# A change to a kernel

A Trainium2 kernel in raw Bass for eight cores. Each change is traced through the code before it is run; then its result is given, and at the end why.

## The inputs

From the reference program:

~~~python
kernel_name = 'mk_prb_d1_jaxref_r4_0fa56d'
~~~

The reference program's inputs, by name, type and shape, before any split over the cores:

~~~text
L0_attn_hidden_states: float32 [1, 2048, 512]
L0_attn_Wq: float32 [512, 512]
L0_attn_Wk: float32 [512, 512]
L0_attn_Wv: float32 [512, 512]
L0_attn_Wo: float32 [512, 512]
L0_attn_Wg1: float32 [16, 512]
L0_attn_Wg2: float32 [512, 16]
L0_attn_o_norm_weight: float32 [16]
L0_ffn_A: float32 [8, 64, 512]
L0_ffn_B: float32 [8, 512, 64]
L0_ffn_Wr: float32 [8, 512]
L0_ffn_br: float32 [8]
~~~

## The kernel

This version passes the check below. Parts that the changes do not touch are left out, as marked.

~~~python
from contextlib import ExitStack
import numpy as np
import concourse.bass as bass
from concourse import mybir
CORES = 8
P = 128
S = 2048
D = 512
NH = 32
HD = 16
HH = HD // 2
CH = 64
NCH = S // CH
# ... lines 14 to 16 left out
KT = D // P
ST = S // P
# ... lines 19 to 21 left out
QT = NQ // P
# ... lines 23 to 28 left out
HB = 4
NHB = NH // HB
# ... lines 31 to 43 left out
AX = mybir.AxisListType
# ... lines 45 to 48 left out
NP_ = len(RUN0)
# ... lines 50 to 96 left out
def wait(eng, sem, value):
    if value > 0:
        eng.wait_ge(sem, value)
def merge_after(h):
    if h in (NH - HB, NH):
        return h // HB - 1
    if HB < h < NH - HB and h % HB == 2:
        return h // HB - 1
    return None
assert [merge_after(_h) for _h in range(NH + 1) if merge_after(_h) is not None] == list(range(NHB))
def gates_at(h):
    bt = (h + 7) // HB
    return bt if (h + 7) % HB == 0 and 2 <= bt < NHB else None
S1_USES = []
for _h in range(NH):
    for _n in range(NP_):
        if _n == 2 and _h >= 2 and gates_at(_h - 2) is not None:
            S1_USES.append(("gates", gates_at(_h - 2)))
        S1_USES.append((_h, _n))
def s1_at(h, n):
    return S1_USES.index((h, n))
MISC_USES = [("low rank", 0), ("km turned", 0), ("km ordered", 0), ("logits", 0), ("km turned", 1), ("km ordered", 1), ("gates", 0), ("gates", 1), ("masks", 0),
             ("max", 0)]
for _h in range(NH + 1):
    if 1 <= _h + 1 < NH:
        MISC_USES.append(("max", _h + 1))
    if merge_after(_h) is not None:
        MISC_USES.append(("merge", merge_after(_h)))
def misc_at(what, i):
    return MISC_USES.index((what, i))
def masks_at(h):
    return misc_at("masks", 0) if h < HB else misc_at("max", h - 2)
def rows_of(h):
    return (h, h + 2) if h and HB <= h + 2 < NH else (h,)
def build(nc, x, xt, xq, wqkv, wlr, wg2, wo, wa, wb, onorm, br, rope, ropeq, krows, cbias, fut, perm, identf, identb, tri,
# ... lines 132 to 134 left out
    m_parts = nc.dram_tensor("m_parts", (NH, HD, NPART, NCH), BF16, kind="Internal").ap()
# ... lines 136 to 138 left out
    with ExitStack() as ctx:
# ... lines 140 to 161 left out
        cbias_sb = sb("cbias_sb", [P, QT, NCH], F32)
        fut_sb = sb("fut_sb", [P, QT, NCH], BF16)
        pick_sb = sb("pick_sb", [P, QT, NP_], F32)
        lr = sb("lr", [P, NQ], F32)
        vall = sb("vall", [P, NH * ST * VW], F32)
        v4 = vall[:].rearrange("p (h t w) -> p h t w", h=NH, t=ST)
        kstack = sb("kstack", [P, RING, S], BF16)
        qstack = sb("qstack", [P, NH, NQ], BF16)
        mstack = sb("mstack", [P, NH, NCH], BF16)
        maskq = sb("maskq", [P, NH, QT, NCH], BF16)
# ... lines 172 to 179 left out
        mean_sb = maskq[:].rearrange("p h t c -> p (h t c)").bitcast(F32)[:, 0:P]
# ... lines 181 to 200 left out
        ksum = sb("ksum", [P, 4, NCH], F32)
        kmT = cs[:, 0].rearrange("p k c -> p (k c)")[:, 0:4 * P]
        kmean = sb("kmean", [P, 4, NCH], F32)
        kmp = sb("kmp", [P, 4, NPART, NCH], BF16)
        perm_sb = sb("perm_sb", [P, NCH], F32)
# ... lines 206 to 213 left out
        GW = NCH + TOPK
# ... lines 215 to 217 left out
        mxp = carve("B", 2 * NP_).rearrange("p (s k) -> p s k", s=2)
        mxs = carve("B", QT * NP_).rearrange("p (t k) -> p t k", t=QT)
# ... lines 220 to 224 left out
        wo_sb = carve("B", KT * D).rearrange("p (k n) -> p k n", k=KT)
        xres = carve("B", QT * D).rearrange("p (t d) -> p t d", t=QT)
# ... lines 227 to 229 left out
        esum = carve("B", QT * D).rearrange("p (t d) -> p t d", t=QT)
        hm = stage[:, 0:KT, :]
        late = qstack[:].rearrange("p h c -> p (h c)").bitcast(F32)
        sq_at = [sq_first[:, NQ * i:NQ * (i + 1)] for i in range(NHB // 2)] + [late[:, NQ * i:NQ * (i + 1)] for i in range(NHB // 2)]
# ... lines 234 to 241 left out
        woh, wol = wh[:, 1], wl[:, 1]
# ... lines 243 to 262 left out
        ld_res = sem("ld_res")
        ld_b = sem("ld_b")
# ... lines 265 to 286 left out
        v_done = sem("v_done")
# ... lines 288 to 295 left out
        misc_done = sem("misc_done")
# ... lines 297 to 301 left out
        s1_read = sem("s1_read")
        mx_step = sem("mx_step")
        mx_ready = sem("mx_ready")
# ... lines 305 to 319 left out
        e_read = sem("e_read")
        res_ready = sem("res_ready")
# ... lines 322 to 338 left out
        wo_high = sem("wo_high")
        wo_split = sem("wo_split")
# ... lines 341 to 353 left out
        def lowest(ops, eng, v):
            wd = unit_width(v)
            eng.wait_ge(mid_done, v + 1)
            wait(eng, lo_done, v)
            ops.tensor_tensor(parts[:, v % 4, :, 2, 0:wd], rot[:, v % 4, :, 0:wd], parts[:, v % 4, :, 1, 0:wd],
                              ALU.subtract).then_inc(lo_done, 1)
        def residual(ops, eng, v):
# ... lines 361 to 363 left out
            wait(eng, ks_done, sum(1 for i in UNITS[:v + 1] if i[0]))
            wait(eng, res_done, v)
            ops.tensor_tensor(rot[:, v % 4, :, 0:wd], rot[:, v % 4, :, 0:wd], parts[:, v % 4, :, 0, 0:wd],
                              ALU.subtract).then_inc(res_done, 1)
        def masked(ops, eng, bt):
            eng.wait_ge(tk_step, 3 * bt + 3)
            mq = maskq[:, HB * bt:HB * bt + HB, :, :]
            ops.tensor_scalar(mq, ghit[:, :, :, 0:NCH], HIT, MASK, ALU.is_lt, ALU.mult).then_inc(mk_step, 1)
            eng.wait_ge(mk_step, bt + 1)
            ops.tensor_tensor(mq, mq, fut_sb[:].unsqueeze(1).broadcast_to((P, HB, QT, NCH)), ALU.add).then_inc(mask_ready, 1)
        @block.sync
        def _(sp):
# ... lines 376 to 396 left out
            sp.dma_start(perm_sb[0:NCH, :], perm).then_inc(ld_small, 16)
# ... lines 398 to 403 left out
            for dst, src in ((idb[:], identb), (tri_sb[:], tri), (own_sb[:], own), (cbias_sb[:], cbias),
                             (fut_sb[:], fut), (pick_sb[:], pick)):
# ... lines 406 to 408 left out
            def load_parts(dst, src, done):
                for a, (r0, r1) in enumerate(PART_ROWS):
                    n = (r1 - r0) // HD
                    sp.dma_start(dst[r0:r1], src[a].unsqueeze(1).broadcast_to((HD, n) + tuple(src.shape[2:]))).then_inc(done, 16)
# ... lines 413 to 461 left out
            sp.dma_start(kstack[KR:P, :, :], krows.unsqueeze(1).broadcast_to((NCH, RING, S))).then_inc(ld_rows, 16)
# ... lines 463 to 479 left out
            sp.wait_ge(misc_done, misc_at("km ordered", 1) + 1)
            sp.wait_ge(b_init, 1)
            sp.dma_start(xres, xqr).then_inc(ld_res, 16)
            for dst, src in ((sel_sb, sel), (means_sb, means), (onorm_sb, onorm), (wo_sb, wo)):
                sp.dma_start(dst, src).then_inc(ld_b, 16)
# ... lines 485 to 492 left out
        def _(pe):
# ... lines 494 to 505 left out
            def spread(n):
# ... lines 507 to 509 left out
                wait(pe, v_read, (0, 4, 8, 8)[n])
                wait(pe, folded, n)
                for t in range(4):
                    mm = pe.matmul(ps[:, ROW_BANK, t * P:(t + 1) * P], rstd[:, n, t:t + 1].broadcast_to((P, P)), idf[:],
# ... lines 514 to 522 left out
            def project_first(u):
                for k in range(KT):
                    pe.wait_ge(wl_done, k + 1)
                    pe.wait_ge(x_split, k + 1)
                    for half in range(2):
                        m = 2 * UNITS[u][1] + half
                        for a, b in ((wh, xh), (wl, xh), (wh, xl)):
                            mm = pe.matmul(pbank(u, half), a[:, 0, k, m * P:(m + 1) * P], b[:, 0, k, :],
                                           start=(k == 0 and a is wh and b is xh), stop=(k == KT - 1 and b is xl))
                mm.then_inc(proj_done, 1)
            def project_keys(u, half):
                w, g, n = UNITS[u]
                m = 2 * g + half
                if half == 0:
                    wait(pe, proj_read, u - 1)
                for k in range(KT):
# ... lines 539 to 541 left out
                    for a, b in ((wh, xh), (wl, xh), (wh, xl)):
                        mm = pe.matmul(pbank(u, half), a[:, 0, k, m * P:(m + 1) * P], b[:, n % 2, k, :],
                                       start=(k == 0 and a is wh and b is xh), stop=(k == KT - 1 and b is xl))
                if half == 1:
                    mm.then_inc(proj_done, 1)
            def project_queries(u):
                pe.wait_ge(ld_wq, 16)
                pe.wait_ge(xnq_ready, 1)
                wait(pe, proj_read, u - 1)
# ... lines 551 to 556 left out
            def v_tile(t):
# ... lines 558 to 564 left out
                wait(pe, v_read, t + 1 - len(V_BANKS))
                for k in range(KT):
                    for a, b in ((xh, wh), (xh, wl), (xl, wh)):
                        mm = pe.matmul(ps[:, V_BANKS[t % len(V_BANKS)], :], a[:, n % 2, k, at:at + P], b[:, 1, k, :],
                                       start=(k == 0 and a is xh and b is wh), stop=(k == KT - 1 and a is xl))
                mm.then_inc(v_done, 1)
            def misc_free(what, i):
                wait(pe, misc_read, misc_at(what, i))
            def low_rank():
# ... lines 574 to 576 left out
                mm.then_inc(misc_done, 1)
            def turn_logits():
# ... lines 579 to 581 left out
                mm.then_inc(misc_done, 1)
            def gate_products(dst, bt):
                for r in range(HB):
                    for t in range(QT):
                        h, at = HB * bt + r, (QT * r + t) * NCH
                        mm = pe.matmul(dst[:, at:at + NCH], qstack[0:KR, h, t * P:(t + 1) * P], mstack[0:KR, h, :],
                                       start=True, stop=True)
                return mm
            def first_gates(bt):
                misc_free("gates", bt)
                pe.wait_ge(ld_m[0], 96)
                gate_products(MISC, bt).then_inc(misc_done, 1)
            def gates(bt):
                i = s1_at("gates", bt)
                wait(pe, s1_read, i - 1)
                if bt == NHB // 2:
# ... lines 598 to 600 left out
            def first_masks():
                pe.wait_ge(mask_ready, 1)
                misc_free("masks", 0)
                for h in range(HB):
                    for t in range(QT):
                        at = (QT * h + t) * P
                        mm = pe.transpose(MISCB[KR:P, at:at + P], maskq[:, h, t, :], idb[:], tile_position=(0, KR))
                mm.then_inc(misc_done, 1)
            def max_rows(h):
                heads = rows_of(h)
                pe.wait_ge(mask_ready, heads[-1] // HB + 1)
                pe.wait_ge(mx_ready, h + 1)
                misc_free("max", h)
                for n, i in enumerate(heads):
                    for t in range(QT):
                        at = (QT * n + t) * P
                        mm = pe.transpose(MISCB[KR:P, at:at + P], maskq[:, i, t, :], idb[:], tile_position=(0, KR))
                mm.then_inc(misc_done, 1)
            def merge(bt):
# ... lines 620 to 624 left out
                mm.then_inc(misc_done, 1)
            def piece(h, n):
                i = s1_at(h, n)
                wait(pe, s1_read, i - 1)
                if n == 0:
                    pe.wait_ge(misc_read, masks_at(h) + 1)
                    pe.wait_ge(ld_stack[h % RING], 48 * (h // RING + 1))
                    if h == 0:
                        pe.wait_ge(ld_rows, 16)
                for quad in range(4):
                    q, r = (RUN0, RUN1)[quad // 2][n]
                    at, o = 32 * quad, S1[i % 2][32 * quad:32 * quad + 32, :]
                    key, q0 = KEYS[q][0] + BW * r, Q_AT[q] + 32 * (quad % 2)
                    mm = pe.matmul(o, qstack[0:P - 1, h, q0:q0 + 32], kstack[0:P - 1, h % RING, key:key + BW],
                                   start=True, stop=(r > 0), tile_position=(0, at))
                for quad in range(4):
                    at, o = 32 * quad, S1[i % 2][32 * quad:32 * quad + 32, :]
                    if (RUN0, RUN1)[quad // 2][n][1] == 0:
                        mm = pe.matmul(o[:, 0:CH], idb[:, at:at + 32], tri_sb[:], start=False, stop=True, tile_position=(0, at))
                mm.then_inc(s1_done, 1)
            def scores(h, g):
                i = NG * h + g
                wait(pe, exp_done, i - 1)
                if i == 1:
                    pe.wait_ge(e_read, QT)
# ... lines 650 to 663 left out
            def values(h, g):
                i = NG * h + g
                pe.wait_ge(exp_done, i + 1)
                if g == 0:
                    wait(pe, pv_read, h)
# ... lines 669 to 673 left out
            def turn_means(g):
                pe.wait_ge(ks_done, key_sums_before(UNITS.index((1, g, NB - 1)) + 1))
                misc_free("km turned", g)
                for i in range(2 * g, 2 * g + 2):
                    mm = pe.transpose(MISC[0:NCH, i * P:(i + 1) * P], ksum[:, i, :], idf[:])
                mm.then_inc(misc_done, 1)
            def order_means(g):
                misc_free("km ordered", g)
                for i in range(2 * g, 2 * g + 2):
                    mm = pe.matmul(MISC[:, i * NCH:(i + 1) * NCH], kmT[0:NCH, i * P:(i + 1) * P], perm_sb[0:NCH, :],
                                   start=True, stop=True)
                mm.then_inc(misc_done, 1)
# ... lines 686 to 739 left out
            def expert(t):
# ... lines 741 to 743 left out
                for k in range(KT):
                    if t == 0:
                        pe.wait_ge(wa_split, k + 1)
                    for a, b in ((xnh, wah), (xnh, wal), (xnl, wah)):
                        mm = pe.matmul(ps[:, 2 + t, :], a[:, k, t * P:(t + 1) * P], b[:, k, :],
                                       start=(k == 0 and a is xnh and b is wah), stop=(k == KT - 1 and a is xnl))
# ... lines 750 to 764 left out
            expert(1)
            pe.wait_ge(v_read, ST)
            piece(0, 0)
            turn_hidden(0)
            piece(0, 1)
            piece(0, 2)
            turn_hidden(1)
            piece(0, 3)
            expert_output(0, 0)
            piece(0, 4)
            expert_output(0, 1)
            piece(1, 0)
            expert_output(0, 2)
            expert_output(0, 3)
            max_rows(0)
            piece(1, 1)
            expert_output(1, 0)
            piece(1, 2)
            expert_output(1, 1)
            piece(1, 3)
            expert_output(1, 2)
            piece(1, 4)
            expert_output(1, 3)
            def wide_at(j):
                b, at = ((0, 0), (0, NQ), (1, 0), (4, 0))[j]
                return ps[:, b, at:at + NQ]
            def mean_squares(batches):
                pe.wait_ge(s1_read, len(S1_USES))
                pe.wait_ge(sq_done, max(batches) + 1)
                for bt in batches:
                    r = 32 * (bt // 2)
                    mm = pe.matmul(ps[r:r + 32, 1, 0:NQ], means_sb[:, bt % 2, :], sq_at[bt], start=(bt % 2 == 0),
                                   stop=(bt % 2 == 1), tile_position=(0, r))
                mm.then_inc(ms_done, 1)
            def turn_squares():
                pe.wait_ge(ms_read, 1)
                rows = 32 * (KT - 1)
                for t in range(QT):
                    mm = pe.transpose(ps[:, 1, NQ + t * P:NQ + t * P + rows], ms_sb[0:rows, t * P:(t + 1) * P],
                                      idf[0:rows, 0:rows])
                mm.then_inc(ms_turned, 1)
            def last_mean_squares(e):
                pe.wait_ge(sq_done, NHB - 1 + e)
                if e == 0:
                    pe.wait_ge(exp_done, NG * NH)
                for t in range(QT):
                    mm = pe.matmul(ps[:, 2 + t, 0:2 * HB], sq_at[NHB - 2 + e][:, t * P:(t + 1) * P], means_sb[:, e, 0:2 * HB],
                                   start=(e == 0), stop=(e == 1))
                if e:
                    mm.then_inc(ms_done, 1)
            def widen(j):
                pe.wait_ge(norm_done, 1 if j < KT - 1 else 2)
                for t in range(QT):
                    mm = pe.transpose(wide_at(j)[:, t * P:(t + 1) * P],
                                      wide[:, t, P * j:P * j + P], idf[:])
# ... lines 820 to 826 stand in the diff
                else:
                    pe.wait_ge(last_split, 1)
                for a, b in ((zh, woh), (zh, wol), (zl, woh)):
                    mm = pe.matmul(ps[:, t, :], a[:, j, t * P:(t + 1) * P], b[:, j, :], start=(j == 0 and a is zh and b is woh),
                                   stop=(j == KT - 1 and a is zl))
                if j == KT - 1:
                    mm.then_inc(o_done, 1)
            for h in range(NH + 1):
                if h < NH:
                    scores(h, 0)
                if h + 2 < NH:
                    piece(h + 2, 0)
                if h >= 1:
                    values(h - 1, 1)
                if h + 2 < NH:
                    piece(h + 2, 1)
                if h >= 1:
                    values(h - 1, 2)
                if h == NH - 2:
                    mean_squares([0, 2, 4, 1, 3, 5])
                if h == NH:
                    last_mean_squares(0)
                if gates_at(h) is not None:
                    gates(gates_at(h))
                if h < NH:
                    scores(h, 1)
                    scores(h, 2)
                if h == NH - 2:
                    turn_squares()
                if h + 2 < NH:
                    piece(h + 2, 2)
                if h + 1 < NH:
                    max_rows(h + 1)
                if h + 2 < NH:
                    piece(h + 2, 3)
                if h == NH - 1:
                    for j in range(KT - 1):
                        widen(j)
                if h < NH:
                    values(h, 0)
                if h + 2 < NH:
                    piece(h + 2, 4)
                if merge_after(h) is not None:
                    merge(merge_after(h))
                if h == HB - 1:
                    pe.wait_ge(ld_b, 16 * 4)
            output(0, 0)
            last_mean_squares(1)
            output(0, 1)
            output(1, 0)
            widen(KT - 1)
            output(1, 1)
            for j in range(2, KT):
                for t in range(QT):
                    output(j, t)
        @block.scalar
        def _(act):
# ... lines 884 to 886 left out
            def token_high(b, k):
# ... lines 888 to 891 left out
                if b > 1 and k == 0:
                    act.wait_ge(v_done, 4 * (b - 1))
# ... lines 894 to 903 left out
            def v_copy(t):
# ... lines 905 to 908 left out
                act.wait_ge(v_done, t + 1)
# ... lines 910 to 962 left out
            act.wait_ge(misc_done, misc_at("low rank", 0) + 1)
            nc.scalar.copy(lr[0:24, :], MISC[0:24, 0:NQ]).then_inc(misc_read, 1)
            def turned_means(g):
                act.wait_ge(misc_done, misc_at("km turned", g) + 1)
                nc.scalar.copy(kmT[0:NCH, 2 * g * P:(2 * g + 2) * P], MISC[0:NCH, 2 * g * P:(2 * g + 2) * P]).then_inc(misc_read, 1)
# ... lines 968 to 989 left out
            for t in range(12, ST):
                v_copy(t)
            def first_mask_rows():
                act.wait_ge(misc_done, misc_at("masks", 0) + 1)
                nc.scalar.copy(qstack[KR:P, 0:HB, :].rearrange("p h c -> p (h c)"), MISCB[KR:P, :]).then_inc(misc_read, 1)
            def max_rows(h):
                act.wait_ge(misc_done, misc_at("max", h) + 1)
# ... lines 997 to 1002 left out
            def expert_sums(t):
                act.wait_ge(e_done, t + 1)
                nc.scalar.copy(esum[:, t, :], ps[:, 4 + t, :]).then_inc(e_read, 1)
# ... lines 1006 to 1013 left out
            def exponential(h, g):
                i = NG * h + g
                act.wait_ge(s2_done, i + 1)
                wait(act, pv_done, i - PROBS + 1)
                nc.scalar.activation(prob[:, i % PROBS, 0:WIDTH[g]], s2_pair(i)[:, 0:WIDTH[g]], ACT.Exp,
                                     scale=float(HD) ** -0.5).then_inc(exp_done, 1)
            def evacuate(h):
                act.wait_ge(pv_done, NG * (h + 1))
                if h >= 2 * HB:
                    act.wait_ge(misc_done, misc_at("merge", h // HB - 2) + 1)
                nc.scalar.copy(stage[:, h % (2 * HB), :], PV).then_inc(pv_read, 1)
            def merged_rows(bt):
                act.wait_ge(misc_done, misc_at("merge", bt) + 1)
                nc.scalar.activation(sq_at[bt], MISC[:, 0:NQ], ACT.Square).then_inc(sq_done, 1)
                if bt == NHB - 1:
                    return
                wait(act, u_done, bt - 1)
# ... lines 1031 to 1035 left out
            for h in range(NH + 1):
                if h < NH:
                    exponential(h, 0)
                if h and merge_after(h - 1) is not None:
                    merged_rows(merge_after(h - 1))
# ... lines 1041 to 1050 left out
            merged_rows(NHB - 1)
# ... lines 1052 to 1055 left out
        def _(dve):
            def centre(k):
                dve.wait_ge(w_mean, 1)
                nc.vector.tensor_tensor(raw[:, 0, k, :], raw[:, 0, k, :], ps[:, W_MEAN[0], :], ALU.subtract).then_inc(w_centred, 1)
            def centre_pair(i):
                dve.wait_ge(w_mean, 2)
                nc.vector.tensor_tensor(raw[:, 1, 2 * i:2 * i + 2, :], raw[:, 1, 2 * i:2 * i + 2, :],
                                        ps[:, W_MEAN[1], :].unsqueeze(1).broadcast_to((P, 2, D)), ALU.subtract).then_inc(w_centred, 1)
            def statistics(n):
# ... lines 1065 to 1073 left out
                nc.vector.tensor_scalar(rstd[:, n, :], mv[:, :, 1], LN_EPS, None, ALU.add).then_inc(ln_step, 1)
# ... lines 1075 to 1077 left out
            def normalise_queries():
                dve.wait_ge(ln_inv, 1)
                for t in range(QT):
                    cp = nc.vector.tensor_scalar(x_sb[:, t, :], x_sb[:, t, :], mv[:, t, 0:1], rstd[:, 0, t:t + 1],
                                                 ALU.subtract, ALU.mult)
                cp.then_inc(xq_ready, 1)
            def fold(n):
                dve.wait_ge(ld_rope[n % 2], 16 * (n // 2 + 1))
                dve.wait_ge(spread_done, n + 1)
                nc.vector.tensor_tensor(cs[:, n % 2], cs[:, n % 2], ps[:, ROW_BANK, :].unsqueeze(1).broadcast_to((P, 2, BW)),
                                        ALU.mult).then_inc(folded, 1)
            def route():
# ... lines 1090 to 1092 left out
                dve.wait_ge(misc_done, misc_at("logits", 0) + 1)
                nc.vector.tensor_tensor(
                    lg[:, :, 0:NE], MISC[:, 0:48].rearrange("p (t r) -> p t r", t=QT)[:, :, 16:16 + NE],
                    br_sb.unsqueeze(1).broadcast_to((P, QT, NE)), ALU.add).then_inc(misc_read, 1)
                dve.wait_ge(misc_read, misc_at("logits", 0) + 1)
                nc.vector.tensor_reduce(lmax8[:, :, 0:1], lg[:, :, 0:NE], AX.X, ALU.max).then_inc(rt_step, 1)
# ... lines 1099 to 1102 left out
                nc.vector.tensor_tensor(lexp, lg[:, :, 0:NE], lmax8[:, :, 0:1].broadcast_to((P, QT, NE)),
                                        ALU.subtract).then_inc(rt_step, 1)
            def route_weight():
                dve.wait_ge(rt_exp, 1)
                nc.vector.tensor_reduce(lsum, lexp, AX.X, ALU.add).then_inc(rt_step, 1)
# ... lines 1108 to 1112 left out
                nc.vector.scalar_tensor_tensor(out=ew[:], in0=lghit[:, :, 0:NE], scalar=HIT,
                                               in1=lsum.unsqueeze(2).broadcast_to((P, QT, NE)),
                                               op0=ALU.is_equal, op1=ALU.mult).then_inc(rt_step, 1)
            def weight_low(k):
                dve.wait_ge(wh_done, k + 1)
                nc.vector.tensor_tensor(wl[:, 0, k, :], raw[:, 0, k, :], wh[:, 0, k, :].bitcast(F32), ALU.subtract).then_inc(wl_done, 1)
            def token_low(b, k):
                n = KT * b + k
                dve.wait_ge(xh_done, n + 1)
                nc.vector.tensor_tensor(xl[:, b % 2, k, :], xt_of(b)[:, k, :], xh[:, b % 2, k, :].bitcast(F32),
                                        ALU.subtract).then_inc(x_split, 1)
            def rotate(u):
# ... lines 1125 to 1131 left out
                wait(dve, rot_done, u - 1)
# ... lines 1133 to 1140 left out
            def key_sums(v):
                w, g, n = UNITS[v]
                dve.wait_ge(rot_done, v + 1)
                nc.vector.tensor_reduce(ksum[:, 2 * g:2 * g + 2, 8 * n:8 * n + 8],
                                        rot[:, v % 4].rearrange("p a (c k) -> p a c k", k=CH), AX.X,
                                        ALU.add).then_inc(ks_done, 1)
# ... lines 1147 to 1189 left out
            rotate(8)
            def split_means(g):
                at = misc_at("km ordered", g)
                dve.wait_ge(misc_done, at + 1)
                here = slice(2 * g, 2 * g + 2)
                sums = MISC[:, 2 * g * NCH:(2 * g + 2) * NCH].rearrange("p (i c) -> p i c", i=2)
                nc.vector.tensor_scalar(kmp[:, here, 0, :], sums, 1.0 / CH, None, ALU.mult).then_inc(km_step, 1)
                dve.wait_ge(km_step, 4 * g + 1)
                nc.vector.scalar_tensor_tensor(out=kmean[:, here, :], in0=sums, scalar=1.0 / CH, in1=kmp[:, here, 0, :],
                                               op0=ALU.mult, op1=ALU.subtract).then_inc(km_step, 1)
                nc.vector.scalar_tensor_tensor(out=kmp[:, here, 1, :], in0=sums, scalar=1.0 / CH, in1=kmp[:, here, 0, :],
                                               op0=ALU.mult, op1=ALU.subtract).then_inc(misc_read, 1)
                dve.wait_ge(km_step, 4 * g + 2)
                dve.wait_ge(misc_read, at + 1)
                nc.vector.tensor_tensor(kmp[:, here, 2, :], kmean[:, here, :], kmp[:, here, 1, :], ALU.subtract).then_inc(km_step, 2)
            rotate(9)
            split_means(0)
            key_sums(8)
            route()
            residual(nc.vector, dve, NU - 1)
            split_means(1)
            lowest(nc.vector, dve, NU - 1)
            route_weight()
            dve.wait_ge(xn_high, 1)
            nc.vector.tensor_tensor(xnl, xnq[:], xnh.bitcast(F32), ALU.subtract).then_inc(xn_split, 1)
            nc.vector.memset(gate[:, :, :, NCH:GW], SENT)
            dve.wait_ge(ld_const, 16 * 6)
            def biased(bt):
                if bt < 2:
                    i, done, read, src = misc_at("gates", bt), misc_done, misc_read, MISC
                else:
                    i, done, read = s1_at("gates", bt), s1_done, s1_read
                    src = S1[i % 2]
                dve.wait_ge(done, i + 1)
                wait(dve, tk_step, 3 * bt)
                nc.vector.tensor_tensor(gate[:, :, :, 0:NCH], src[:, 0:HB * QT * NCH].rearrange("p (h t c) -> p h t c", h=HB, t=QT),
                                        cbias_sb[:].unsqueeze(1).broadcast_to((P, HB, QT, NCH)), ALU.add).then_inc(read, 1)
            def largest(bt, r):
                if r == 0 and bt < 2:
                    dve.wait_ge(misc_read, misc_at("gates", bt) + 1)
                elif r == 0:
                    dve.wait_ge(s1_read, s1_at("gates", bt) + 1)
                for t in range(QT):
                    cp = nc.vector.max(top8[:, r, t, :], gate[:, r, t, 0:NCH])
                if r == HB - 1:
                    cp.then_inc(tk_step, 1)
            def chosen(bt, r):
                if r == 0:
                    dve.wait_ge(tk_step, 3 * bt + 1)
                    nc.vector.memset(top8[:, :, :, TOPK:8], SENT).then_inc(tk_step, 1)
                    dve.wait_ge(tk_step, 3 * bt + 2)
                    wait(dve, mk_step, bt)
                for t in range(QT):
                    cp = nc.vector.match_replace(ghit[:, r, t, :], top8[:, r, t, :], gate[:, r, t, :], HIT)
                if r == HB - 1:
# ... lines 1245 to 1260 stand in the diff
                nc.vector.tensor_tensor(hw[:, t, :].rearrange("p (e r) -> p e r", e=NE),
                                        ps[:, 2 + t, :].rearrange("p (e r) -> p e r", e=NE),
                                        ew[:, t, :].unsqueeze(2).broadcast_to((P, NE, RANK)), ALU.mult).then_inc(hw_done, 1)
            for bt in range(2):
                biased(bt)
                for r in range(HB):
                    largest(bt, r)
                for r in range(HB):
                    chosen(bt, r)
                if bt == 0:
                    masked(nc.vector, dve, 0)
            dve.wait_ge(lo_done, NU)
            dve.sem_inc(b_init, 1)
            weigh(0)
# ... lines 1275 to 1284 stand in the diff
                return ps[:, b, at:at + NQ]
            def spread_heads(part, y, at):
                n = at.stop - at.start
                for t in range(QT):
                    cp = nc.vector.scalar_tensor_tensor(out=wide[:, t, HD * at.start:HD * at.stop].rearrange("p (n d) -> p n d", d=HD),
                                                        in0=part[:, t].unsqueeze(2).broadcast_to((P, n, HD)), scalar=1.5,
                                                        in1=y[:, t].unsqueeze(2).broadcast_to((P, n, HD)), op0=ALU.add, op1=ALU.mult)
                cp.then_inc(norm_done, 1)
            def inverse_roots():
                here = slice(0, 2 * HB * (KT - 1))
                x, minus_half, y = newton[:, 0, :, here], newton[:, 1, :, here], norm[:, :, here]
                sq = newton[:, 2, :, here]
                mean = ps[:, 1, NQ:2 * NQ].rearrange("p (t j n) -> p t j n", t=QT, n=32)[:, :, 0:KT - 1, 0:2 * HB]
                dve.wait_ge(ms_turned, 1)
                nc.vector.tensor_copy(x.rearrange("p t (j n) -> p t j n", j=KT - 1), mean)
                nc.vector.tensor_scalar(minus_half.rearrange("p t (j n) -> p t j n", j=KT - 1), mean, -0.5, None,
                                        ALU.mult).then_inc(root_step, 1)
                dve.wait_ge(root_step, 1)
                nc.vector.tensor_scalar(sq.bitcast(I32), x.bitcast(I32), 1, None, ALU.logical_shift_right).then_inc(root_step, 1)
                dve.wait_ge(root_step, 2)
                nc.vector.tensor_scalar(y.bitcast(I32), sq.bitcast(I32), -1, RSQRT_GUESS, ALU.mult, ALU.add).then_inc(root_step, 1)
                for i in range(3):
                    dve.wait_ge(root_step, 3 * i + 3)
                    nc.vector.tensor_tensor(sq, y, y, ALU.mult).then_inc(root_step, 1)
                    dve.wait_ge(root_step, 3 * i + 4)
                    nc.vector.tensor_tensor(sq, sq, minus_half, ALU.mult).then_inc(root_step, 1)
                    dve.wait_ge(root_step, 3 * i + 5)
                    if i < 2:
                        nc.vector.scalar_tensor_tensor(out=y, in0=sq, scalar=1.5, in1=y, op0=ALU.add, op1=ALU.mult).then_inc(root_step, 1)
                    else:
                        spread_heads(sq, y, here)
            def normed(j):
                dve.wait_ge(wide_done, max(j + 1, 2))
                if j < KT - 1:
                    dve.wait_ge(u_done, 2 * j + 2)
                else:
                    dve.wait_ge(last_step, 2)
                nc.vector.tensor_tensor(z[:, j, :], wide_at(j), u_sb[:, j, :], ALU.mult).then_inc(z_done, 1)
            def gate_last():
                dve.wait_ge(sq_done, NHB)
                dve.wait_ge(u_done, NHB - 1)
                nc.vector.scalar_tensor_tensor(out=merged[:, 1, :], in0=MISC[:, 0:NQ], scalar=onorm_sb[:, 1:2], in1=sig[:, KT - 1, :],
                                               op0=ALU.mult, op1=ALU.mult).then_inc(last_step, 1)
                dve.wait_ge(last_step, 1)
                nc.vector.tensor_tensor(u_sb[:, KT - 1, :], u_sb[:, KT - 1, :], merged[:, 1, :], ALU.add).then_inc(last_step, 1)
            def evacuate(h):
                dve.wait_ge(pv_done, NG * (h + 1))
# ... lines 1332 to 1345 stand in the diff
                    biased(bt)
                if gating:
                    for r in range(2 * (step % 2), 2 * (step % 2) + HB // 2):
                        if step < 2:
                            largest(bt, r)
                        else:
                            chosen(bt, r)
                for n in range(2, NP_):
                    if h + 2 < NH:
                        piece(h + 2, n)
                if NH - 2 <= h < NH:
                    evacuate(h - 1)
                if h == NH - 2:
                    dve.wait_ge(ms_done, 1)
                    nc.vector.tensor_copy(ms_sb[0:32 * (KT - 1), :], ps[0:32 * (KT - 1), 1, 0:NQ]).then_inc(ms_read, 1)
                    inverse_roots()
                if h == NH - 1:
                    for j in range(KT - 1):
                        normed(j)
            evacuate(NH - 1)
            gate_last()
            dve.wait_ge(root_done, 1)
            at = slice(2 * HB * (KT - 1), NH)
            nc.vector.reciprocal(norm[:, :, at], norm[:, :, at]).then_inc(last_step, 1)
            dve.wait_ge(last_step, 3)
            nc.vector.tensor_copy(wide[:, :, P * (KT - 1):].rearrange("p t (n d) -> p t n d", d=HD),
                                  norm[:, :, at].unsqueeze(3).broadcast_to((P, QT, 2 * HB, HD))).then_inc(norm_done, 1)
            normed(KT - 1)
            dve.wait_ge(last_high, 1)
            nc.vector.tensor_tensor(zl[:, KT - 1, :], z[:, KT - 1, :], zh[:, KT - 1, :].bitcast(F32), ALU.subtract).then_inc(last_split, 1)
            dve.wait_ge(res_ready, 1)
            for t in range(QT):
                dve.wait_ge(o_done, t + 1)
                nc.vector.tensor_tensor(osb[:, t, :], ps[:, t, :], xres[:, t, :], ALU.add).then_inc(o_read, 1)
        @block.gpsimd
        def _(pool):
            for i in range(2):
                pool.wait_ge(wh_done, KT + i + 1)
                nc.gpsimd.tensor_tensor(wl[:, 1, 2 * i:2 * i + 2, :].rearrange("p k n -> p (k n)"),
                                        raw[:, 1, 2 * i:2 * i + 2, :].rearrange("p k n -> p (k n)"),
                                        wh[:, 1, 2 * i:2 * i + 2, :].rearrange("p k n -> p (k n)").bitcast(F32),
                                        ALU.subtract).then_inc(wlv_done, 1)
            pool.wait_ge(wlv_done, 2)
            pool.wait_ge(wl_done, KT)
            pool.wait_ge(x_split, 2 * KT)
            pool.wait_ge(ln_step, 3 + 1)
            nc.gpsimd.memset(v4[:, :, :, HD:VW], 1.0).then_inc(ones_set, 1)
            def rotation_sums(u):
                wd = unit_width(u)
                pool.wait_ge(proj_read, u + 1)
                wait(pool, lo_done, u - 3)
                pr = prod[:, u % 2, :, 0:wd]
                nc.gpsimd.tensor_tensor(rot[:, u % 4, 0, 0:wd], pr[:, 0], pr[:, 1], ALU.subtract)
                nc.gpsimd.tensor_tensor(rot[:, u % 4, 1, 0:wd], pr[:, 2], pr[:, 3], ALU.add).then_inc(rot_done, 1)
            for n in range(2):
                u = first_unit(n)
                rotation_sums(u)
                rotation_sums(u + 1)
                for v in (u, u + 1):
                    residual(nc.gpsimd, pool, v)
                for v in (u, u + 1):
                    lowest(nc.gpsimd, pool, v)
            rotation_sums(4)
            residual(nc.gpsimd, pool, 4)
            rotation_sums(5)
            lowest(nc.gpsimd, pool, 4)
            rotation_sums(6)
            residual(nc.gpsimd, pool, 5)
            lowest(nc.gpsimd, pool, 5)
            rotation_sums(7)
            residual(nc.gpsimd, pool, 6)
            residual(nc.gpsimd, pool, 7)
            lowest(nc.gpsimd, pool, 6)
            lowest(nc.gpsimd, pool, 7)
            rotation_sums(8)
            rotation_sums(9)
            residual(nc.gpsimd, pool, 8)
            lowest(nc.gpsimd, pool, 8)
            pool.wait_ge(wa_high, 1)
            for k in range(KT):
                nc.gpsimd.tensor_tensor(wal[:, k, :], wa_sb[:, k, :], wah[:, k, :].bitcast(F32), ALU.subtract).then_inc(wa_split, 1)
            pool.wait_ge(ld_const, 16 * 6)
            masked(nc.gpsimd, pool, 1)
# ... lines 1429 to 1434 stand in the diff
                    pool.wait_ge(sig_done, 2)
                    pool.wait_ge(ld_b, 16 * 4)
                pool.wait_ge(misc_read, misc_at("merge", bt) + 1)
                nc.gpsimd.tensor_tensor(merged[:, e, :], merged[:, e, :], onorm_sb[:, e:e + 1].broadcast_to((P, NQ)),
                                        ALU.mult).then_inc(u_step, 1)
                pool.wait_ge(u_step, bt + j + 1)
                if e == 0:
                    nc.gpsimd.tensor_tensor(u_sb[:, j, :], merged[:, e, :], sig[:, j, :], ALU.mult).then_inc(u_done, 1)
                else:
# ... lines 1444 to 1466 stand in the diff
           L0_attn_o_norm_weight, L0_ffn_A, L0_ffn_B, L0_ffn_Wr, L0_ffn_br):
    import ml_dtypes
    import concourse.bacc as bacc
    from concourse.bass_utils import run_bass_kernel_spmd
    bf = ml_dtypes.bfloat16
    def tiled(w):
        return np.ascontiguousarray(w.reshape(KT, P, -1).transpose(1, 0, 2))
    x = np.asarray(L0_attn_hidden_states).reshape(NCH, CH, D)
    halves = np.arange(D).reshape(2, 16, 2, HH).transpose(0, 2, 1, 3).reshape(-1)
    wqkv = np.stack([tiled(np.asarray(L0_attn_Wq).T[:, halves]), tiled(np.asarray(L0_attn_Wk).T[:, halves]),
                     tiled(np.asarray(L0_attn_Wv).T)])
    wlr = tiled(np.concatenate([np.asarray(L0_attn_Wg1).T, np.asarray(L0_ffn_Wr).T], axis=1))
    inv = (np.float32(1.0) / np.float32(10000.0) ** (np.arange(0, HD, 2, dtype=np.float32) / np.float32(HD))).astype(np.float32)
    after = np.arange(CH)[None, :] > np.arange(CH)[:, None]
    tri = np.tile(np.where(after, MASK, 0.0), (2, 1)).astype(bf)
    full, none, late = np.full((CH, CH), MASK), np.zeros((CH, CH)), np.where(after.T, MASK, 0.0)
    own = np.stack([np.block([[full, late], [late, none]]),
                    np.block([[late, full], [none, late]])], axis=1).astype(bf)
    pick = np.full((P, QT, NP_), -SENT, np.float32)
    for half, run in enumerate((RUN0, RUN1)):
        for t, names in enumerate(("CD", "BA")):
            for n, (q, _) in enumerate(run):
                if q in names:
                    pick[CH * half:CH * half + CH, t, n] = 0.0
    sel = np.zeros((P, 2, 32), np.float32)
    means = np.zeros((P, 2, 32), np.float32)
    onorm = np.zeros((P, 2), np.float32)
    for e in range(2):
        for r in range(4):
            sel[32 * r:32 * r + HD, e, HD * e:HD * e + HD] = np.eye(HD)
            sel[32 * r + HD, e, HD - HD * e:2 * HD - HD * e] = 1.0
            means[32 * r + HD * e:32 * r + HD * e + HD, e, 2 * r + e] = 1.0 / HD
            means[32 * r + HD - HD * e, e, 2 * r + e] = RMS_EPS
            onorm[32 * r + HD * e:32 * r + HD * e + HD, e] = np.asarray(L0_attn_o_norm_weight).reshape(HD)
    rows = np.arange(D).reshape(KT, 2, HB, HD).transpose(0, 2, 1, 3).reshape(-1)
    shared = {
        "wqkv": wqkv, "wlr": wlr, "wg2": np.ascontiguousarray(np.asarray(L0_attn_Wg2).T[:, rows]),
        "wo": tiled(np.asarray(L0_attn_Wo).T[rows]), "wa": tiled(np.asarray(L0_ffn_A).reshape(NE * RANK, D).T),
        "wb": tiled(np.asarray(L0_ffn_B).transpose(0, 2, 1).reshape(NE * RANK, D)),
        "onorm": onorm, "br": np.asarray(L0_ffn_br),
        "identf": np.eye(P, dtype=np.float32), "identb": np.eye(P).astype(bf), "tri": tri, "own": own, "pick": pick,
        "sel": sel, "means": means,
    }
    def rotation(chunks):
        pos = (np.asarray(chunks)[:, None] * CH + np.arange(CH)).reshape(-1).astype(np.float32)
        ang = pos[None, :] * inv[:, None]
        return np.tile(np.stack([np.cos(ang), np.sin(ang)], axis=1), (16, 1, 1)).astype(np.float32)
    maps, queries = [], []
    for c in range(CORES):
        a, b, cc, d = c, 2 * CORES - 1 - c, 2 * CORES + c, 4 * CORES - 1 - c
        keys = [d, cc, b, a] + [n for n in range(NCH) if n not in (a, b, cc, d)]
        mine = [cc, d, b, a]
        gates = [n for n in range(NCH) if n != d] + [d]
        ids = np.asarray(gates)
        tok = np.repeat(np.asarray(mine).reshape(QT, 2), CH, axis=1).T
# ... lines 1522 to 1524 left out
        krows[NCH - 1] = -1
# ... lines 1526 to 1538 left out
    y = np.empty((NCH, CH, D), np.float32)
# ... lines 1540 to 1542 left out
~~~

## The check

Each version is built for the chip and then run in the instruction-level simulator with its race detector on. The run must end, and the outputs must be finite and agree with the reference within bounds. A version can fail by a data race, a semaphore race, a deadlock, NaN or inf, wrong values, a read of memory that it has not written, or a refusal by the build. The simulator fills memory that was never written with NaN and refuses most reads of bytes that still belong to an earlier tile. The race detector takes semaphore waits and drains, with what follows from them, as order. Queue order serves between TensorE's matmuls and transposes, except in the row-tile case below; on another engine it does not order a compute instruction's write after an earlier compute instruction's read, whatever the distance. It also counts as data races, when nothing orders them, two engines on one PSUM bank and 32-partition quadrant, reads included; two matmuls from different row tiles of one tiling mode into one bank and quadrant; and two Pool instructions in which different Q7 cores both read or both write the same 16 partitions, the cores being counted from each operand's start partition. A wait on an engine's compute instruction covers its earlier compute instructions. Most reads of SBUF or PSUM bytes last written under another tensor's name are refused, padding included.

## Change 1, to the kernel above

~~~diff
--- before.py
+++ after.py
@@ -820,7 +820,7 @@
                 mm.then_inc(wide_done, 1)
             def output(j, t):
                 if j == 0:
-                    pe.wait_ge(wo_split, 1)
+                    pe.wait_ge(wo_split, KT)
                     pe.wait_ge(z_done, KT - 1)
                 if j < KT - 1:
                     pe.wait_ge(z_split, j + 1)
@@ -1245,16 +1245,11 @@
                     cp.then_inc(tk_step, 1)
             def piece(h, n):
                 i = s1_at(h, n)
+                if n == 0:
+                    if h >= 2:
+                        dve.wait_ge(mx_step, 3 * (h - 2) + 1)
                 dve.wait_ge(s1_done, i + 1)
                 nc.vector.tensor_reduce(mxp[:, h % 2, n:n + 1], S1[i % 2], AX.X, ALU.max).then_inc(s1_read, 1)
-            def maxima_own(h):
-                dve.wait_ge(s1_read, s1_at(h, NP_ - 1) + 1)
-                nc.vector.tensor_tensor(mxs, mxp[:, h % 2, :].unsqueeze(1).broadcast_to((P, QT, NP_)), pick_sb[:],
-                                        ALU.add).then_inc(mx_step, 1)
-            def maxima(h):
-                dve.wait_ge(mx_step, h + 1)
-                dve.wait_ge(misc_done, masks_at(h) + 1)
-                nc.vector.tensor_reduce(maskq[:, h, :, NCH - 1:NCH], mxs, AX.X, ALU.max).then_inc(mx_ready, 1)
             def weigh(t):
                 dve.wait_ge(h_done, t + 1)
                 dve.wait_ge(rt_step, 7)
@@ -1275,10 +1270,7 @@
             weigh(1)
             for n in range(NP_):
                 piece(0, n)
-            maxima_own(0)
-            piece(1, 0)
-            maxima(0)
-            for n in range(1, NP_):
+            for n in range(NP_):
                 piece(1, n)
             def wide_at(j):
                 b, at = ((0, 0), (0, NQ), (1, 0), (4, 0))[j]
@@ -1332,14 +1324,9 @@
                 dve.wait_ge(misc_done, misc_at("merge", h // HB - 2) + 1)
                 nc.vector.tensor_copy(stage[:, h % (2 * HB), :], PV).then_inc(pv_read, 1)
             for h in range(NH + 1):
-                if h + 2 < NH:
-                    piece(h + 2, 0)
-                if h + 1 < NH:
-                    maxima_own(h + 1)
-                if h + 2 < NH:
-                    piece(h + 2, 1)
-                if h + 1 < NH:
-                    maxima(h + 1)
+                for n in range(2):
+                    if h + 2 < NH:
+                        piece(h + 2, n)
                 bt, step = (h + 7) // HB, (h + 7) % HB
                 gating = 2 <= bt < NHB
                 if gating and step == 0:
@@ -1429,6 +1416,17 @@
             pool.wait_ge(ld_res, 16)
             pool.wait_ge(e_read, QT)
             nc.gpsimd.tensor_tensor(xres, xres, esum, ALU.add).then_inc(res_ready, 1)
+            def maxima(h):
+                pool.wait_ge(s1_read, s1_at(h, NP_ - 1) + 1)
+                nc.gpsimd.tensor_tensor(mxs, mxp[:, h % 2, :].unsqueeze(1).broadcast_to((P, QT, NP_)), pick_sb[:],
+                                        ALU.add).then_inc(mx_step, 1)
+                pool.wait_ge(mx_step, 3 * h + 1)
+                nc.gpsimd.tensor_tensor(mxs[:, :, 0:2], mxs[:, :, 0:2], mxs[:, :, 2:4], ALU.max).then_inc(mx_step, 1)
+                pool.wait_ge(mx_step, 3 * h + 2)
+                nc.gpsimd.tensor_tensor(mxs[:, :, 0:1], mxs[:, :, 0:1], mxs[:, :, 1:2], ALU.max).then_inc(mx_step, 1)
+                pool.wait_ge(mx_step, 3 * h + 3)
+                pool.wait_ge(misc_done, masks_at(h) + 1)
+                nc.gpsimd.tensor_tensor(maskq[:, h, :, NCH - 1:NCH], mxs[:, :, 0:1], mxs[:, :, 4:5], ALU.max).then_inc(mx_ready, 1)
             def gated(bt):
                 e, j = bt % 2, bt // 2
                 if bt == 0:
@@ -1444,23 +1442,29 @@
                     nc.gpsimd.tensor_tensor(merged[:, e, :], merged[:, e, :], sig[:, j, :], ALU.mult).then_inc(u_step, 1)
                     pool.wait_ge(u_step, bt + j + 2)
                     nc.gpsimd.tensor_tensor(u_sb[:, j, :], u_sb[:, j, :], merged[:, e, :], ALU.add).then_inc(u_done, 1)
-            for bt in range(2, NHB):
-                masked(nc.gpsimd, pool, bt)
-                if bt >= 3:
-                    gated(bt - 3)
-                if bt == 2:
-                    pool.wait_ge(ld_b, 16 * 4)
-                    pool.wait_ge(v_done, ST)
-                    nc.gpsimd.tensor_copy(woh, wo_sb).then_inc(wo_high, 1)
-                    pool.wait_ge(wo_high, 1)
-                    nc.gpsimd.tensor_tensor(wol, wo_sb, woh.bitcast(F32), ALU.subtract).then_inc(wo_split, 1)
             def split_quarter(j):
                 pool.wait_ge(z_done, j + 1)
                 nc.gpsimd.tensor_copy(zh[:, j, :], z[:, j, :]).then_inc(z_high, 1)
                 pool.wait_ge(z_high, j + 1)
                 nc.gpsimd.tensor_tensor(zl[:, j, :], z[:, j, :], zh[:, j, :].bitcast(F32), ALU.subtract).then_inc(z_split, 1)
-            for bt in range(NHB - 3, NHB - 1):
-                gated(bt)
+            def output_weights(k):
+                if k == 0:
+                    pool.wait_ge(ld_b, 16 * 4)
+                    pool.wait_ge(v_done, ST)
+                nc.gpsimd.tensor_copy(woh[:, k, :], wo_sb[:, k, :]).then_inc(wo_high, 1)
+                pool.wait_ge(wo_high, k + 1)
+                nc.gpsimd.tensor_tensor(wol[:, k, :], wo_sb[:, k, :], woh[:, k, :].bitcast(F32), ALU.subtract).then_inc(wo_split, 1)
+            maxima(0)
+            for h in range(NH):
+                if h + 1 < NH:
+                    maxima(h + 1)
+                bt = (h + 7) // HB
+                if h >= 2 and merge_after(h - 2) is not None:
+                    gated(merge_after(h - 2))
+                if h in range(HB + 1, HB + 1 + KT):
+                    output_weights(h - HB - 1)
+                if (h + 7) % HB == HB - 1 and 2 <= bt < NHB:
+                    masked(nc.gpsimd, pool, bt)
             for j in range(KT - 1):
                 split_quarter(j)
 def kernel(L0_attn_hidden_states, L0_attn_Wq, L0_attn_Wk, L0_attn_Wv, L0_attn_Wo, L0_attn_Wg1, L0_attn_Wg2,
~~~

### Trace

1. The hunks in the diff's order.
 - PE `output(0, t)`: the wait on `wo_split` goes from 1 to KT.
 - DVE `piece(h, n)`: a new wait at n = 0, h >= 2 on `mx_step` for 3*(h-2)+1. `maxima_own` and `maxima` are removed (buffers `mxs`, `mxp`, `maskq[..., NCH-1]`; semaphores `mx_step`, `mx_ready`, `misc_done`).
 - DVE start: `maxima_own(0)` and `maxima(0)` go, leaving pieces of heads 0 and 1 in a row.
 - DVE main loop: the calls for head h+1 go.
 - Pool: a new `maxima(h)`, with four `tensor_tensor` instructions, stands after the `xres` addition.
 - Pool: the old loop over `bt` is replaced by `output_weights(k)` in quarters, `maxima(0)`, and a loop over h with `maxima(h + 1)`, `gated`, `output_weights` and `masked`.

2. `wo_split`. With D = 512 and P = 128, KT = 4. `output_weights(k)` runs for h in 5, 6, 7, 8, so k = 0..3. Each increments `wo_high` and `wo_split` once, and the low part waits `wo_high >= k + 1`. PE waits for 4, exactly the number of increments. The first quarter carries the `ld_b` and `v_done` waits, and the later quarters follow them in program order. This closes.

3. Arithmetic of the new maximum. RUN0 supplies NP_ pieces; PE issues `piece(0, 0)` to `piece(0, 4)` and DVE loops over NP_, so NP_ = 5. `mxs` is [P, 2, 5]. The second instruction folds columns 2:4 into 0:2, the third folds column 1 into 0, and the fourth takes column 0 against column 4. All five columns are covered. Operands are in SBUF, none in PSUM, so Pool is allowed. The output has shape [P, QT, 1], as do both inputs.

4. Does Pool order its own steps? The Trainium skill (GPSIMD) says consecutive Pool instructions are no barrier between cores. The waits are 3h+1, 3h+2 and 3h+3; for h = 0 they are 1, 2, 3, for h = 15 they are 46, 47, 48, and for h = 31 they are 94, 95, 96. Each follows the matching increment by the same engine, so every read-after-write inside `maxima` closes.

5. `mxp` reuse. DVE `piece(2, 0)` overwrites `mxp[:, 0, 0]`, last read by the first instruction of `maxima(0)`. The wait is `mx_step >= 1`, which that instruction gives. For h = 17 it is 46, given by `maxima(15)`. For h = 31 it is 88 = 3*29+1, given by `maxima(29)`. The parity buffers match and pieces 1 to 4 come after the same wait. Closed.

6. `mxs` reuse: could the first write of `maxima(h + 1)` overtake the last read of `maxima(h)`? It waits for `s1_read` of piece (h+1, 4). On PE, that piece is issued after `max_rows(h)`: for head 1, `max_rows(0)` precedes `piece(1, 1)`; for head 2, the iteration at 0 has `max_rows(1)` before `piece(2, 3)`. `max_rows(h)` waits `mx_ready >= h + 1`, which the last instruction of `maxima(h)` gives. The order holds through PE and DVE.

7. That same dependence on `max_rows` raises a question of liveness at the start: does Pool reach `maxima(0)` before PE needs it? The Pool program after the weight splits and `pool.wait_ge(ld_const, 16 * 6)` is:
 `masked(nc.gpsimd, pool, 1)`
 `pool.wait_ge(ld_res, 16)`
 `pool.wait_ge(e_read, QT)`
 `nc.gpsimd.tensor_tensor(xres, xres, esum, ALU.add).then_inc(res_ready, 1)`
 then only definitions, and then `maxima(0)`. The four chunks of 64 queries make NQ = 256, so QT = 2. Pool therefore waits at `e_read >= 2` before any new `mx_ready` increment.

8. Who raises `e_read`? ACT's `expert_sums(t)` does: `act.wait_ge(e_done, t + 1)`, then the copy of `ps[:, 4 + t, :]` and `then_inc(e_read, 1)`. One increment per t, so 2 needs `expert_sums(1)`, which needs `e_done >= 2`, the finished expert output of t = 1. The body of `expert_output` is left out; its calls are printed, and the bank `ps[:, 5, :]` for t = 1 can be complete only after `expert_output(1, 3)`.

9. The PE order at that point, by hand:
 `piece(0, 0)`, `turn_hidden(0)`, `piece(0, 1)`, `piece(0, 2)`, `turn_hidden(1)`, `piece(0, 3)`, `expert_output(0, 0)`, `piece(0, 4)`, `expert_output(0, 1)`, `piece(1, 0)`, `expert_output(0, 2)`, `expert_output(0, 3)`, `max_rows(0)`, `piece(1, 1)`, `expert_output(1, 0)`, ..., `piece(1, 4)`, `expert_output(1, 3)`.
 All four t = 1 products stand behind `max_rows(0)`, which holds `pe.wait_ge(mx_ready, h + 1)`, that is `mx_ready >= 1`.

10. Does anything else give `mx_ready` its first increment? Before the change DVE did, in `maxima(0)` straight after `piece(1, 0)`, without touching `e_read`. The diff removes that function and its call. The only remaining printed increment is the fourth instruction of Pool's `maxima`. The semaphore therefore stays 0 until Pool passes its `e_read` wait.

11. The cycle: PE at `max_rows(0)` waits for `mx_ready = 1`; Pool gives it only after `e_read = 2`; ACT gives the second `e_read` only after `e_done = 2`; PE gives that only with `expert_output(1, 3)`, after `max_rows(0)`. Could a wait be satisfied early by another count? `e_done` is consumed as t + 1, and a count of 2 before t = 1 is computed would have let ACT copy an unfinished bank in the passing version. A sequencer cannot pass its blocked wait, so no schedule escapes. DVE stops as well, after `piece(1, 0)`, waiting on `s1_done` for `piece(1, 1)`.

12. The remaining Pool loop, briefly. `masked(bt)` falls at h with (h+7) % 4 = 3, so bt = 2 at h = 4; head 8's maximum comes at h = 7, later than the mask in Pool's program, and its `misc_done` wait is for `max_rows(6)`, which waits `mask_ready >= 3`, so that order is kept. `gated(merge_after(h - 2))` runs from batch 0 (at h = HB + 2 + 2 = 8) to batch 6 (at h = 30), before `split_quarter`. These do not affect the earlier stop.

13. Weighing. Register arithmetic, semaphore totals and reuse of `mxp` and `mxs` close. The move of `maxima(0)` behind `pool.wait_ge(e_read, QT)` forms a circular wait PE -> Pool -> ACT -> PE, met on every schedule before the first attention score. The forecast is that the run stops with PE at `max_rows(0)` and Pool at the `e_read` wait, before any output can be compared.

Verdict before the run: it deadlocks (chance of passing: 3 in 100).

### Result

The version was refused by the build.

~~~text
AssertionError: tensor_tensor on nc.gpsimd: max with in0 dt.float32, in1 dt.float32 and out dt.float32 has no Pool-engine datapath: with a floating-point out the Pool engine runs only pow, or add, subtract and mult on floating-point inputs (neuron-cc: NCC_IBIR766 "the Pool engine only supports pow/add/subtract/mult for float TensorTensor", or NCC_IXCG966 / NCC_IXCG083 when in0 is a 32- or 64-bit integer); use nc.vector.tensor_tensor
  line 1541, in kernel: build(nc, *args, out)
  line 1367, in build: @block.gpsimd
  line 1457, in _: maxima(0)
  line 1424, in maxima: nc.gpsimd.tensor_tensor(mxs[:, :, 0:2], mxs[:, :, 0:2], mxs[:, :, 2:4], ALU.max).then_inc(mx_step, 1)
~~~

## Trying a fix

The message names a Pool `tensor_tensor` with `max` on dt.float32 inputs and output, which has no datapath there; lines 1541, 1367, 1457 and 1424 lead to the second instruction of Pool's `maxima`. The change brought it in. The third and fourth instructions are the same slip. A repair that stays on Pool must fold five values per `t` there without that form. `masked` already runs `tensor_scalar` there, so two `ALU.max` steps with `[P, 1]` operands fold columns 1 and 2, then 3 and 4. One instruction per `t` (QT = 2) after the addition keeps three `mx_step` counts per head, so DVE's `3 * (h - 2) + 1` stands. Hidden behind the refusal is the circular wait of steps 7 to 11: `maxima(0)` must precede Pool's `e_read` wait. The `xres` addition therefore moves behind it.

~~~diff
--- before.py
+++ after.py
@@ -1414,7 +1414,4 @@
             pool.wait_ge(ld_const, 16 * 6)
             masked(nc.gpsimd, pool, 1)
-            pool.wait_ge(ld_res, 16)
-            pool.wait_ge(e_read, QT)
-            nc.gpsimd.tensor_tensor(xres, xres, esum, ALU.add).then_inc(res_ready, 1)
             def maxima(h):
                 pool.wait_ge(s1_read, s1_at(h, NP_ - 1) + 1)
@@ -1422,10 +1419,13 @@
                                         ALU.add).then_inc(mx_step, 1)
                 pool.wait_ge(mx_step, 3 * h + 1)
-                nc.gpsimd.tensor_tensor(mxs[:, :, 0:2], mxs[:, :, 0:2], mxs[:, :, 2:4], ALU.max).then_inc(mx_step, 1)
-                pool.wait_ge(mx_step, 3 * h + 2)
-                nc.gpsimd.tensor_tensor(mxs[:, :, 0:1], mxs[:, :, 0:1], mxs[:, :, 1:2], ALU.max).then_inc(mx_step, 1)
+                for t in range(QT):
+                    nc.gpsimd.tensor_scalar(mxs[:, t, 0:1], mxs[:, t, 0:1], mxs[:, t, 1:2], mxs[:, t, 2:3],
+                                            ALU.max, ALU.max).then_inc(mx_step, 1)
                 pool.wait_ge(mx_step, 3 * h + 3)
                 pool.wait_ge(misc_done, masks_at(h) + 1)
-                nc.gpsimd.tensor_tensor(maskq[:, h, :, NCH - 1:NCH], mxs[:, :, 0:1], mxs[:, :, 4:5], ALU.max).then_inc(mx_ready, 1)
+                for t in range(QT):
+                    cp = nc.gpsimd.tensor_scalar(maskq[:, h, t, NCH - 1:NCH], mxs[:, t, 0:1], mxs[:, t, 3:4], mxs[:, t, 4:5],
+                                                 ALU.max, ALU.max)
+                cp.then_inc(mx_ready, 1)
             def gated(bt):
                 e, j = bt % 2, bt // 2
@@ -1456,4 +1456,7 @@
                 nc.gpsimd.tensor_tensor(wol[:, k, :], wo_sb[:, k, :], woh[:, k, :].bitcast(F32), ALU.subtract).then_inc(wo_split, 1)
             maxima(0)
+            pool.wait_ge(ld_res, 16)
+            pool.wait_ge(e_read, QT)
+            nc.gpsimd.tensor_tensor(xres, xres, esum, ALU.add).then_inc(res_ready, 1)
             for h in range(NH):
                 if h + 1 < NH:
~~~

No float maximum of two tensors remains on Pool, and `mx_ready` reaches 1 before Pool waits on `e_read`. Before `max_rows(1)`, PE's `scores(0, 1)` already waits for `e_read` at QT, so `maxima(1)` behind that wait adds no cycle. Each dependent read keeps a `mx_step` wait, and `mx_ready` covers both final writes. The chief risk is a refusal of `max` with two pointer scalars on Pool; a smaller one lies in left-out lines. Chance of passing: 72 in 100.

The patched version passed the check.

The run confirms that the build takes `tensor_scalar` with two `ALU.max` steps on Pool, and the check passed; the patched version was not run on a chip. The patch cures the fault for the check and gives up nothing of the move to Pool. Moving the `xres` addition was not tested alone. "must precede" assumes PE's printed order, and the circular wait rests partly on the left-out body of `expert_output`.

## Why change 1 failed

The refusal, which the builder raises while emitting the program, turns on engine, instruction form, operation and dtype together, wherever the operands lie. Before the change a Vector `tensor_reduce` took this maximum, so no float maximum was asked of Pool. The circular wait has its own rule: before it raises a count, a producer may not wait for work that its consumer issues only after the wait on that count. Formerly DVE raised `mx_ready` without `e_read`.

On a chip. The build refuses this version, so no program exists and nothing reaches a chip.

The trace in hindsight. Step 3 went wrong. It wrote "Operands are in SBUF, none in PSUM, so Pool is allowed", which checks memory and shape but never the operation. The printed kernel gave a hint: every Pool `tensor_tensor` printed in it uses `ALU.subtract`, `ALU.add` or `ALU.mult`, and each printed maximum ran on `nc.vector`. The Trainium skill (GPSIMD) directs elementwise "add/mul/max" on a tile to Vector, and the message refuses the float `tensor_tensor` maximum on Pool outright.

The circular wait of steps 7 to 11 is likely real, but no run shows it: the failing version was refused before it could run, and the patched version removed both faults at once. Step 13 forecast it as the outcome, although a build refusal precedes any run. The counts in steps 2, 4 and 5 and the loop positions in step 12 hold on recount. In the patched version `mx_step` still rises by three per head, so the wait in `piece` keeps its arithmetic.

To carry over. When a change moves an elementwise instruction from Vector to Pool, check the ALU operation against its instruction form and operand types as well as the memory: a float `tensor_tensor` with `ALU.max` is refused there, while the `tensor_scalar` form was accepted. Settle such build rules before following waits at run time.
